# A change to a kernel

A Trainium2 kernel in Tile for eight cores. Each change is traced through the code before it is run; then its result is given, and at the end why.

## The inputs

From the reference program:

~~~python
kernel_name = 'mk_adj_resnorm_d1_adj_256_233329'
_drawn_inputs = setup_float32
def setup_float32(seed: int = 0):
    np.random.seed(seed)
    _w = jnp.asarray
    def _rec_inputs():
        import jax
        import jax.numpy as jnp
        _gk = jax.random.key(0)
        x = -0.0005207 + 1.001 * jax.random.normal(jax.random.fold_in(_gk, 1), (8, 2048, 256), jnp.float32)
        _a = jax.random.bernoulli(jax.random.fold_in(_gk, 2), 0.0078125, (8, 2048, 2048))
        _a = jnp.logical_or(_a, jnp.swapaxes(_a, -1, -2))
        _a = jnp.logical_or(_a, jnp.eye(2048, dtype=bool))
        _af = _a.astype(jnp.float32)
        _af = _af * jax.random.uniform(jax.random.fold_in(_gk, 3), (8, 2048, 2048), jnp.float32, 0.05, 1)
        adj = _af
        return x, adj
    x, adj = _rec_inputs()
    def _L0_gnn_setup():
        import math
        import jax, jax.numpy as jnp
        import numpy as np
        HIDDEN = 256
        HEADS = 8
        HEAD_DIM = HIDDEN // HEADS
        key = jax.random.key(0)
        ks = jax.random.split(key, 8)
        b, n = (2, 4096)
        node_state = jax.random.normal(ks[0], (b, n, HIDDEN), dtype=jnp.float32)
        adjacency = jax.random.uniform(ks[1], (b, n, n), dtype=jnp.float32)
        s = 1.0 / math.sqrt(HIDDEN)
        Wq = jax.random.uniform(ks[2], (HIDDEN, HIDDEN), jnp.float32, -s, s)
        Wk = jax.random.uniform(ks[3], (HIDDEN, HIDDEN), jnp.float32, -s, s)
        Wv = jax.random.uniform(ks[4], (HIDDEN, HIDDEN), jnp.float32, -s, s)
        Wo = jax.random.uniform(ks[5], (HIDDEN, HIDDEN), jnp.float32, -s, s)
        bo = jax.random.uniform(ks[6], (HIDDEN,), jnp.float32, -s, s)
        return {'node_state': node_state, 'adjacency': adjacency, 'Wq': Wq, 'Wk': Wk, 'Wv': Wv, 'Wo': Wo, 'bo': bo}
    _L0_gnn_all = _L0_gnn_setup()
    _L0_gnn_in = {k: v for k, v in _L0_gnn_all.items() if k in ('Wq', 'Wk', 'Wv', 'Wo', 'bo', )}
    del _L0_gnn_all
    return {
        "x": x,
        "adj": adj,
        "L0_gnn_Wq": _L0_gnn_in["Wq"],
        "L0_gnn_Wk": _L0_gnn_in["Wk"],
        "L0_gnn_Wv": _L0_gnn_in["Wv"],
        "L0_gnn_Wo": _L0_gnn_in["Wo"],
        "L0_gnn_bo": _L0_gnn_in["bo"],
    }
def setup_float32(seed=0):
    import zlib
    import numpy as np
    out = dict(_drawn_inputs(seed))
    spreads = {}
    factors = {}
    for name, (base, spread) in spreads.items():
        noise = np.random.default_rng([zlib.crc32(name.encode()), seed]).standard_normal(out[name].shape)
        drawn = base * np.exp(spread * noise) if base else spread * noise
        out[name] = jnp.asarray(drawn.astype(out[name].dtype))
    for name, factor in factors.items():
        out[name] = (out[name] * factor).astype(out[name].dtype)
    return out
def setup_inputs():
    return {k: jnp.asarray(v).astype(jnp.bfloat16) for k, v in setup_float32(0).items()}
~~~

## The kernel

This version passes the check below.

~~~python
from contextlib import ExitStack
import concourse.tile as tile
from concourse import bass, mybir
from concourse.masks import make_identity
F32 = mybir.dt.float32
BF16 = mybir.dt.bfloat16
ACTF = mybir.ActivationFunctionType
ALU = mybir.AluOpType
ENG = mybir.EngineType
N = 2048
D = 256
QB = 512
NCH = N // QB
NKB = 16
REC_LO, REC_HI = 2.0 ** -90, 2.0 ** 40
ADJ_HI = 2.0 ** 60
SCALE = 32.0 ** -0.5
GROUPS = [(0, 3), (3, 3), (6, 2)]
LAG = 4
LAG0 = 6
V_ACT = ()
EARLY = 18
SKIPS = ((5, 20), (9, 24), (13, 28))
NG = 18
BLOCKS = [(0, 0, 4), (1, 0, 4), (2, 0, 4), (3, 0, 2), (3, 2, 1), (3, 3, 1)]
LAST = len(BLOCKS) - 1
def input_shard_spec():
    b = ("core_a", "core_b", "hbm")
    return {"x": (b, None, None), "adj": (b, None, None)}
def kernel(tc: tile.TileContext, ins: dict, outs: list) -> None:
    nc = tc.nc
    x, adj = ins["x"], ins["adj"]
    out = outs[0]
    with ExitStack() as es:
        const = es.enter_context(tc.sbuf_pool(name="const", bufs=1))
        ms = es.enter_context(ExitStack())
        adjp = ms.enter_context(tc.sbuf_pool(name="adjp", bufs=2))
        pp = ms.enter_context(tc.sbuf_pool(name="pp", bufs=10))
        small = ms.enter_context(tc.sbuf_pool(name="small", bufs=2))
        pools = {}
        ident = const.tile([128, 128], BF16, name="ident")
        make_identity(nc, ident[:])
        V1 = const.tile([128, NKB, 8, 33], BF16, name="V1")
        nc.gpsimd.memset(V1[:, :, :, 32:33], 1.0)
        onesrow = const.tile([128, QB], BF16, name="onesrow")
        nc.vector.memset(onesrow[:], 1.0)
        bomat = const.tile([128, D], BF16, name="bomat")
        nc.gpsimd.memset(bomat[:], 0.0)
        eps = const.tile([128, 1], F32, name="eps")
        nc.gpsimd.memset(eps[:], 1e-5)
        eps6 = const.tile([128, 1], F32, name="eps6")
        nc.gpsimd.memset(eps6[:], 1e-6)
        RECS = const.tile([128, 16, 8, 1], F32, name="RECS")
        amax = const.tile([128, NCH, 8], F32, name="amax")
        good = const.tile([128, NG], BF16, name="good")
        flag = const.tile([1, 2], mybir.dt.int32, name="flag")
        xn = const.tile([128, NCH, 4, D], BF16, name="xn")
        wn = {}
        adjn = {}
        def load_x(c, eng=None):
            (eng or nc.sync).dma_start(out=xn[:, c, :, :], in_=x[0, c * QB:(c + 1) * QB, :].rearrange("(p t) c -> p t c", t=4))
        def load_w(nm):
            wn[nm] = const.tile([128, 2, D], BF16, name="wn" + nm)
            nc.sync.dma_start(out=wn[nm][:], in_=ins["L0_gnn_" + nm].rearrange("(a p) c -> p a c", p=128))
        def load_adj(qc, cs=range(4)):
            src = adj[0, qc * QB:(qc + 1) * QB, :].rearrange("(p t) k -> p t k", t=4)
            for c in cs:
                adjn[qc, c] = adjp.tile([128, 4, QB], BF16, name="adjn%d" % c, tag="adjn%d" % c)
                nc.sync.dma_start(out=adjn[qc, c][:], in_=src[:, :, c * QB:(c + 1) * QB])
        load_x(0, nc.scalar)
        load_w("Wq")
        load_w("Wk")
        load_x(1)
        load_w("Wv")
        load_adj(0, [0])
        load_x(2)
        load_adj(0, [1])
        load_x(3)
        load_adj(0, [2, 3])
        load_w("Wo")
        nc.sync.dma_start(out=bomat[0:1, :], in_=ins["L0_gnn_bo"][None, :])
        load_adj(1)
        wT = {}
        xT = const.tile([128, 2, N], BF16, name="xT")
        QT = [const.tile([128, N], BF16, name="QT%d" % g) for g in range(2)]
        KT = [const.tile([128, N], BF16, name="KT%d" % g) for g in range(2)]
        QZ = const.tile([128, 2, N], BF16, name="QZ")
        nc.gpsimd.memset(QZ[:], 0.0)
        adjT = {}
        step = [0, False]
        def copy(eng, dst, src):
            if eng == "act":
                nc.scalar.copy(dst, src)
            else:
                nc.vector.tensor_copy(out=dst, in_=src)
        def mtile(shape, dt):
            if step[1]:
                return pools["acc"].tile(shape, dt, name="acc", tag="acc")
            return pools["misc"].tile(shape, dt, name="m", tag="m")
        def weight_T(nm, eng="dve", ps=None):
            wT[nm] = const.tile([128, 2, D], BF16, name="wT" + nm)
            ps = mtile([128, 2 * QB], BF16) if ps is None else ps
            for a in range(2):
                for c in range(2):
                    nc.tensor.transpose(ps[:, c * D + a * 128: c * D + (a + 1) * 128], wn[nm][:, a, c * 128:(c + 1) * 128], ident[:])
            copy(eng, wT[nm][:].rearrange("p c d -> p (c d)"), ps[:, 0:QB])
        def x_T(c, eng="dve", ps=None):
            ps = mtile([128, 2 * QB], BF16) if ps is None else ps
            for a in range(2):
                for t in range(4):
                    nc.tensor.transpose(ps[:, a * QB + t * 128:a * QB + (t + 1) * 128], xn[:, c, t, a * 128:(a + 1) * 128], ident[:])
            copy(eng, xT[:, :, c * QB:(c + 1) * QB], ps[:].rearrange("p (a q) -> p a q", a=2))
        def proj_T(dst, nm, g, c, eng="dve", ps=None):
            ps = mtile([128, QB], F32) if ps is None else ps
            for a in range(2):
                nc.tensor.matmul(ps[:], wT[nm][:, a, g * 128:(g + 1) * 128], xT[:, a, c * QB:(c + 1) * QB],
                                 start=a == 0, stop=a == 1)
            copy(eng, dst[g][:, c * QB:(c + 1) * QB], ps[:])
            if dst is QT and g == 1:
                for j in range(2):
                    o = 64 + 32 * j
                    nc.sync.dma_start(out=QZ[o:o + 32, j, c * QB:(c + 1) * QB], in_=QT[1][o:o + 32, c * QB:(c + 1) * QB])
        def proj_V(g, c, eng="dve"):
            h0, nh = GROUPS[g]
            M = 32 * nh
            ps = mtile([128, 4, M], F32)
            for t in range(4):
                for a in range(2):
                    nc.tensor.matmul(ps[:, t, :], xT[:, a, c * QB + t * 128: c * QB + (t + 1) * 128],
                                     wT["Wv"][:, a, h0 * 32:h0 * 32 + M], start=a == 0, stop=a == 1)
            a = (V1[:, c * 4:c * 4 + 4, h0:h0 + nh, 0:32], ps[:].rearrange("p t (h d) -> p t h d", h=nh))
            if eng == "act":
                later.setdefault((step[0] + 1, "act"), []).append((0, copy, (eng,) + a))
            else:
                copy(eng, *a)
        def adj_T(qc, kp):
            if kp == 0:
                adjT[qc] = adjp.tile([128, NKB, QB], BF16, name="adjT")
            ps = mtile([128, 2, QB], BF16)
            for i in range(2):
                kb = kp * 2 + i
                c, t = kb // 4, kb % 4
                for qt in range(4):
                    nc.tensor.transpose(ps[:, i, qt * 128:(qt + 1) * 128],
                                        adjn[qc, c][:, qt, t:QB:4], ident[:])
            nc.vector.tensor_scalar(out=adjT[qc][:, kp * 2:kp * 2 + 2, :], in0=ps[:], scalar1=1e-6, scalar2=None,
                                    op0=ALU.add, op1=ALU.max, accum_out=amax[:, qc, kp:kp + 1])
        def warm(n):
            ps = mtile([128, QB], F32)
            for _ in range(n):
                nc.tensor.matmul(ps[:], onesrow[:, 0:128], onesrow[:], start=True, stop=True)
        slots = []
        first = {}
        for b, (c, t0, nt) in enumerate(BLOCKS):
            R = 4 // nt
            for g in range(3):
                first[b, g] = len(slots)
                slots += [(b, g, kb) for kb in range(0, NKB, R)]
        NS = len(slots)
        stile, ptile = {}, {}
        accs = {}
        attn_sb = {}
        def scores(i):
            b, g, kb = slots[i]
            c, t0, nt = BLOCKS[b]
            R, W = 4 // nt, nt * 128
            h0, nh = GROUPS[g]
            q0 = c * QB + t0 * 128
            s = pools["s"].tile([128, nh, R, W], F32, name="s", tag="s")
            for r in range(R):
                if g == 2:
                    for j in range(nh):
                        nc.tensor.matmul(s[:, j, r, :], KT[1][:, (kb + r) * 128:(kb + r + 1) * 128],
                                         QZ[:, j, q0:q0 + W], start=True, stop=True)
                    continue
                for j in range(nh):
                    f, o = (h0 + j) // 4, 32 * ((h0 + j) % 4)
                    nc.tensor.matmul(s[:, j, r, :], KT[f][o:o + 32, (kb + r) * 128:(kb + r + 1) * 128],
                                     QT[f][o:o + 32, q0:q0 + W], start=True, stop=True, tile_position=(o, 0))
            stile[i] = s
        def exp(i):
            b, g, kb = slots[i]
            nt = BLOCKS[b][2]
            nh = GROUPS[g][1]
            st = stile.pop(i)
            if i == NS - 1:
                ptile[i] = [pp.tile([128, nh, 2, nt * 128], BF16, name="p", tag="p") for _ in range(2)]
                for n, p in enumerate(ptile[i]):
                    nc.scalar.activation(p[:], st[:, :, 2 * n:2 * n + 2, :], ACTF.Exp, scale=SCALE)
                return
            p = pp.tile([128, nh, 4 // nt, nt * 128], BF16, name="p", tag="p")
            nc.scalar.activation(p[:].rearrange("p h r w -> p (h r w)"), st[:].rearrange("p h r w -> p (h r w)"),
                                 ACTF.Exp, scale=SCALE)
            ptile[i] = [p]
        def mult(i):
            b, g, kb = slots[i]
            c, t0, nt = BLOCKS[b]
            R, W = 4 // nt, nt * 128
            nh = GROUPS[g][1]
            R //= len(ptile[i])
            for n, p in enumerate(ptile[i]):
                k0 = kb + n * R
                a = adjT[c][:, k0:k0 + R, t0 * 128:t0 * 128 + W].unsqueeze(1).to_broadcast([128, nh, R, W])
                nc.vector.tensor_tensor(out=p[:], in0=p[:], in1=a, op=ALU.mult)
        def pv(i):
            b, g, kb = slots[i]
            nt = BLOCKS[b][2]
            R = 4 // nt
            h0, nh = GROUPS[g]
            hs, nhs, a = group_heads(b, g)
            if kb == 0 and h0 == hs:
                accs[b, a] = pools["misc" if b == LAST and g == 2 else "acc"].tile(
                    [128, nt, nhs, 33], F32, name="acc", tag="m" if b == LAST and g == 2 else "acc")
            acc = accs[b, a]
            ps = ptile.pop(i)
            for r in range(R):
                p, rp = ps[r * len(ps) // R], r % (R // len(ps))
                for j in range(nh):
                    for qt in range(nt):
                        nc.tensor.matmul(acc[:, qt, h0 - hs + j, :], p[:, j, rp, qt * 128:(qt + 1) * 128], V1[:, kb + r, h0 + j, :],
                                         start=(kb + r == 0 and h0 == hs and j == 0 and qt == 0), stop=kb + r == NKB - 1,
                                         skip_group_check=True)
        def group_heads(b, g):
            if b == LAST:
                return GROUPS[2] + (2,) if g == 2 else (0, 6, 0)
            return (0, 8, 0) if BLOCKS[b][2] == 1 else GROUPS[g] + (g,)
        def group_rec(b, g):
            c, t0, nt = BLOCKS[b]
            h0, nh, a = group_heads(b, g)
            nc.vector.reciprocal(RECS[:, c * 4 + t0:c * 4 + t0 + nt, h0:h0 + nh, :], accs[b, a][:, :, :, 32:33])
        def group_out(b, g):
            c, t0, nt = BLOCKS[b]
            h0, nh, a = group_heads(b, g)
            acc = accs.pop((b, a))
            if h0 == 0:
                attn_sb[b] = small.tile([128, nt, 8, 32], BF16, name="attn", tag="attn")
            rec = RECS[:, c * 4 + t0:c * 4 + t0 + nt, h0:h0 + nh, :]
            nc.vector.tensor_tensor(out=attn_sb[b][:, :, h0:h0 + nh, :], in0=acc[:, :, :, 0:32],
                                    in1=rec.to_broadcast([128, nt, nh, 32]), op=ALU.mult)
        def check_adj():
            ok = small.tile([128, NCH * 8], F32, name="oka", tag="oka")
            nc.vector.tensor_scalar(out=ok[:], in0=amax[:].rearrange("p c k -> p (c k)"), scalar1=ADJ_HI, scalar2=None, op0=ALU.is_le)
            nc.vector.tensor_reduce(out=good[:, 17:18], in_=ok[:], axis=mybir.AxisListType.X, op=ALU.min)
        def check_recs(t0, t1):
            n = (t1 - t0) * 8
            r = RECS[:, t0:t1, :, :].rearrange("p t h o -> p (t h o)")
            ok = small.tile([128, n], F32, name="ok", tag="ok")
            nc.vector.tensor_scalar(out=ok[:], in0=r, scalar1=REC_HI, scalar2=None, op0=ALU.is_le)
            both = good[:, 0:16] if n == 16 else ok[:]
            nc.vector.scalar_tensor_tensor(out=both, in0=r, scalar=REC_LO, in1=ok[:], op0=ALU.is_ge, op1=ALU.mult)
            if n > 16:
                nc.vector.tensor_reduce(out=good[:, 16:17], in_=ok[:], axis=mybir.AxisListType.X, op=ALU.min)
        attnT, ysb, mvs, rstds = {}, {}, {}, {}
        def attn_T(b):
            nt = BLOCKS[b][2]
            ps = mtile([128, 2, nt * 128], BF16)
            for t in range(nt):
                for a in range(2):
                    nc.tensor.transpose(ps[:, a, t * 128:(t + 1) * 128],
                                        attn_sb[b][:, t, a * 4:(a + 1) * 4, :].rearrange("p h d -> p (h d)"), ident[:])
            attnT[b] = small.tile([128, 2, nt * 128], BF16, name="attnT", tag="attnT")
            nc.vector.tensor_copy(out=attnT[b][:], in_=ps[:])
        def y_part(b, ts):
            c, t0, nt = BLOCKS[b]
            if b not in mvs:
                mvs[b] = small.tile([128, nt, 2], F32, name="mv", tag="mv")
                ysb[b] = small.tile([128, nt, D], F32, name="ysb", tag="ysb")
            ps = mtile([128, len(ts), D], F32)
            for n, t in enumerate(ts):
                nc.tensor.matmul(ps[:, n, :], ident[:], xn[:, c, t0 + t, :], start=True, stop=False)
                nc.tensor.matmul(ps[:, n, :], onesrow[:, 0:128], bomat[:], start=False, stop=False)
                for g in range(2):
                    nc.tensor.matmul(ps[:, n, :], attnT[b][:, g, t * 128:(t + 1) * 128], wT["Wo"][:, g, :],
                                     start=False, stop=g == 1)
            nc.vector.tensor_copy(out=ysb[b][:, ts[0]:ts[-1] + 1, :], in_=ps[:])
        sts = {}
        def ln_stats(b, t):
            sts[b, t] = small.tile([128, 6], F32, name="st", tag="st")
            nc.vector.bn_stats(out=sts[b, t][:], in_=ysb[b][:, t, :])
        def ln_aggr(b, t):
            nc.vector.bn_aggr(out=mvs[b][:, t, :], in_=sts.pop((b, t))[:])
        def ln_rstd(b):
            nt = BLOCKS[b][2]
            lnv = small.tile([128, nt], F32, name="lnv", tag="lnv")
            rstds[b] = small.tile([128, nt], F32, name="rstd", tag="rstd")
            nc.scalar.activation(lnv[:], mvs[b][:, :, 1], ACTF.Ln, bias=eps[:])
            nc.scalar.activation(rstds[b][:], lnv[:], ACTF.Exp, scale=-0.5)
        ress = {}
        def ln_apply(b, t):
            c, t0, nt = BLOCKS[b]
            if b not in ress:
                ress[b] = small.tile([128, nt * D + NG * (b == len(BLOCKS) - 1)], BF16, name="res", tag="res")
            res = ress[b]
            if b < len(BLOCKS) - 1:
                nc.vector.tensor_scalar(out=res[:, t * D:(t + 1) * D], in0=ysb[b][:, t, :], scalar1=mvs[b][:, t, 0:1],
                                        scalar2=rstds[b][:, t:t + 1], op0=ALU.subtract, op1=ALU.mult)
            else:
                yc = pp.tile([128, D], F32, name="yc", tag="p")
                nc.vector.tensor_scalar(out=yc[:], in0=ysb[b][:, t, :], scalar1=mvs[b][:, t, 0:1], scalar2=None, op0=ALU.subtract)
                nc.vector.tensor_scalar(out=res[:, 0:D], in0=yc[:], scalar1=rstds[b][:, t:t + 1], scalar2=None, op0=ALU.mult)
            if t < nt - 1:
                return
            last = b == len(BLOCKS) - 1
            W = nt * D + NG * last
            ev = adjp.tile([128, 8, W], BF16, name="every", tag="every")
            parts = [slice(0, 64), slice(64, 128)] if last else [slice(0, 128)]
            with tc.collective(replica_groups=[list(range(8))], shared_outs=[ev[:]], sems=len(parts)) as cc:
                for ps, recv in zip(parts, cc.sems):
                    cc.remote_dma_broadcast_einops(ev[ps], res[ps], remote_sem=recv, repeat="R p f -> S p R f")
                for ps, recv in zip(parts, cc.sems):
                    cc.wait_inc(recv, 16, acquire=[ev[ps]])
            for h, ps in enumerate(parts):
                dst = out[:, c * QB:(c + 1) * QB, :].rearrange("r (p t) c -> p r t c", t=4)[ps]
                eng = nc.scalar if h else nc.sync
                if nt == 1:
                    eng.dma_start(out=dst[:, :, t0, :], in_=ev[ps, :, 0:D])
                else:
                    for r in range(8):
                        eng.dma_start(out=dst[:, r, t0:t0 + nt, :], in_=ev[:, r, :].rearrange("p (t c) -> p t c", t=nt))
            if last:
                nc.vector.tensor_reduce(out=flag[0:1, 0:1], in_=ev[0:1, :, D:D + NG], axis=mybir.AxisListType.XY, op=ALU.min)
        tasks = []
        later = {}
        def task(due, ready, cost, fn, *a):
            tasks.append([due, ready, len(tasks), cost, fn, a])
        for c in range(1, 4):
            if c > 1:
                task(4 * c - 4, 0, 650, x_T, c)
                task(4 * c - 3, 0, 650, proj_T, KT, "Wk", 0, c)
        def vtask(due, cost, g, c, on_act):
            task(due, 0, 0 if on_act else cost, proj_V, g, c, "act" if on_act else "dve")
        for c in range(4):
            vtask(4 * c + LAG0 - 1, 600, 0, c, c in V_ACT)
        for kp in range(1, 8):
            task(2 * kp + sum(u <= 2 * kp + n for n, (u, v) in enumerate(SKIPS)), 0, 650, adj_T, 0, kp)
        f = first[0, 1]
        task(f - 5, 0, 650, proj_T, QT, "Wq", 1, 0)
        for c in range(4):
            task(f + 4 * c - (5 if c == 0 else 4), 0, 650, proj_T, KT, "Wk", 1, c)
            vtask(f + 4 * c + LAG - 2, 600, 1, c, False)
            vtask(first[0, 2] + 4 * c + LAG - 2, 450, 2, c, False)
        task(first[1, 0], 20, 480, weight_T, "Wo")
        for b in range(1, 4):
            c = BLOCKS[b][0]
            f = first[b, 0]
            for kp in range(8):
                R = 4 // BLOCKS[b][2]
                task(f + 2 * kp // R - 1, first[b - 1, 0] + LAG + 2, 610, adj_T, c, kp)
            for g in range(2):
                task(first[b, g] - 4, first[b - 1, 0] + LAG + 2, 610, proj_T, QT, "Wq", g, c)
        eng3 = {ENG.PE, ENG.Activation, ENG.DVE}
        with tc.manual_schedule(engines=eng3):
            nc.scalar.preload_act_table_set("natural_log_exp_and_others")
            with tc.psum_pool(name="pro", bufs=1) as pro:
                bank = {}
                for n in ("Wq", "xa", "xb", "Wk", "Qa", "Qb", "K", "K2"):
                    dt = F32 if n[0] in "QK" else BF16
                    bank[n] = pro.tile([128, QB if dt == F32 else 2 * QB], dt, name="pro_" + n)
                def fill(n):
                    for _ in range(n):
                        nc.tensor.matmul(bank["K2"][:], onesrow[:, 0:128], onesrow[:], start=True, stop=True)
                def proj_cols(dst, nm, n, c0, c1, eng):
                    ps = bank[n]
                    for a in range(2):
                        nc.tensor.matmul(ps[:, 0:c1 - c0], wT[nm][:, a, 0:128], xT[:, a, c0:c1], start=a == 0, stop=a == 1)
                    copy(eng, dst[0][:, c0:c1], ps[:, 0:c1 - c0])
                fill(4)
                weight_T("Wq", "act", bank["Wq"])
                for a in range(2):
                    for t in range(4):
                        nc.tensor.transpose(bank["x" + "ab"[a]][:, t * 128:(t + 1) * 128], xn[:, 0, t, a * 128:(a + 1) * 128], ident[:])
                    copy("dve", xT[:, a, 0:QB], bank["x" + "ab"[a]][:, 0:QB])
                weight_T("Wk", "act", bank["Wk"])
                proj_cols(QT, "Wq", "Qa", 0, 256, "dve")
                proj_cols(QT, "Wq", "Qb", 256, 512, "act")
                proj_cols(KT, "Wk", "K", 0, 128, "act")
                proj_cols(KT, "Wk", "K2", 128, 512, "dve")
                x_T(1, "dve", bank["Wk"])
            pools["s"] = ms.enter_context(tc.tile_pool(name="sps", bufs=2, space=bass.MemoryType.PSUM, reuse_waits="tile"))
            pools["acc"] = ms.enter_context(tc.tile_pool(name="acc", bufs=1, space=bass.MemoryType.PSUM, reuse_waits="tile"))
            pools["misc"] = ms.enter_context(tc.tile_pool(name="misc", bufs=1, space=bass.MemoryType.PSUM, reuse_waits="tile"))
            scores(0)
            adj_T(0, 0)
            step[1] = True
            weight_T("Wv")
            step[1] = False
            scores(1)
            proj_T(KT, "Wk", 0, 1)
            aT = None
            def tail_T(a):
                ps = pools["s"].tile([128, 128], BF16, name="s", tag="s")
                nc.tensor.transpose(ps[:], attn_sb[LAST][:, 0, a * 4:(a + 1) * 4, :].rearrange("p h d -> p (h d)"), ident[:])
                return ps
            npv = nm = 0
            lag = [{0: (LAG0,LAG0,LAG), 5: (LAG, 3, 2)}.get(b, (LAG,) * 3)[g] for b, g, kb in slots]
            credit = 0
            short = [any(g == 2 for b, g, kb in slots[i + 1:i + (3 if slots[i][1] == 1 else 2)]) for i in range(NS)] + [False] * (LAG + 2)
            avail = [0]
            for v in short:
                avail.append(avail[-1] + (not v))
            def work(i):
                nonlocal credit
                did = 0
                while True:
                    ready = sorted(t for t in tasks if t[1] <= i)
                    if not ready:
                        break
                    press = any(avail[max(t[0], i)] - avail[i] < m + 1 for m, t in enumerate(ready))
                    if not press and short[i]:
                        break
                    if did and ready[0][0] > i:
                        break
                    if not did and not press and credit < ready[0][3] and i >= EARLY or did == 2:
                        break
                    step[1] = did == 1 and i <= LAG0 - 2
                    t = ready[0]
                    tasks.remove(t)
                    t[4](*t[5])
                    credit -= t[3]
                    did += 1
                    step[1] = False
                    if t[4] in (attn_T, y_part):
                        b = t[5][0]
                        nt = BLOCKS[b][2]
                        h = 0
                        if t[4] is y_part:
                            ts = t[5][1]
                            h = ts[-1] + 1
                            for u in ts:
                                later.setdefault((i + 1 + u - ts[0], "pre"), []).append((335, ln_stats, (b, u)))
                                later.setdefault((i + 1 + u - ts[0], "dve"), []).append((75, ln_aggr, (b, u)))
                        if h < nt:
                            task(i + (12 if b < 2 else 1), i + (2 if b < 2 else 1), 300, y_part, b, list(range(nt))[h:h + 1])
                        else:
                            q = i + (4 if b < 4 else 3)
                            later.setdefault((q, "act"), []).append((0, ln_rstd, (b,)))
                            for u in range(nt):
                                later.setdefault((q + (b < 4) + u, "dve"), []).append((340, ln_apply, (b, u)))
                return did
            later[first[4, 0], "dve"] = [(200, check_adj, ())]
            later[first[LAST, 0] - 3, "dve"] = [(400, check_recs, (0, 14))]
            for i in range(NS + LAG + 2):
                step[0] = i
                if i < NS:
                    exp(i)
                    credit = min(max(credit, -800) + (462 if GROUPS[slots[i][1]][1] == 3 else 150), 1000)
                for cost, fn, a in later.pop((i, "act"), []):
                    fn(*a)
                if i + 2 < NS:
                    scores(i + 2)
                for cost, fn, a in later.pop((i, "pre"), []):
                    fn(*a)
                    credit -= cost
                if i < EARLY:
                    did = work(i)
                    if i < LAG0 and did < 2:
                        step[1] = True
                        warm(1)
                        step[1] = False
                n = i + 1 - len([v for v in SKIPS if v[0] <= i < v[1]])
                while nm < min(n, NS):
                    mult(nm)
                    nm += 1
                for cost, fn, a in later.pop((i, "dve"), []):
                    fn(*a)
                    credit -= cost
                if i >= EARLY:
                    did = work(i)
                n = 0
                while npv < NS and n < 2 + (npv >= first[4, 0]):
                    k = npv
                    b, g, kb = slots[k]
                    nt = BLOCKS[b][2]
                    if i < k + lag[k] or nm <= k or kb == 0 and not (nt == 1 and g) and (accs or n == 0 and k > 0 and i == k + lag[k] and i < NS):
                        break
                    pv(k)
                    npv += 1
                    n += 1
                    c, t0, nt = BLOCKS[b]
                    if kb == NKB - 4 // nt and sum(group_heads(b, g)[:2]) == sum(GROUPS[g]):
                        e = i + 1
                        later.setdefault((e, "dve" if b == LAST else "pre"), []).append((40 * nt, group_rec, (b, g)))
                        later.setdefault((e, "dve"), []).append((125 * nt, group_out, (b, g)))
                        if g == 2 and b < len(BLOCKS) - 1:
                            task(e + (12 if b < 2 else 1), e + (2 if b < 2 else 1), 150 * nt, attn_T, b)
                        break
                if i == NS + 1:
                    aT = [pp.tile([128, 128], BF16, name="aT", tag="p") for a in range(2)]
                    ps0 = tail_T(0)
                    y = pools["acc"].tile([128, 1, D], F32, name="acc", tag="acc")
                    nc.tensor.matmul(y[:, 0, :], ident[:], xn[:, BLOCKS[LAST][0], BLOCKS[LAST][1], :], start=True, stop=False)
                    nc.tensor.matmul(y[:, 0, :], onesrow[:, 0:128], bomat[:], start=False, stop=False)
                for qc, f in ((2, first[1, 0] - 2), (3, first[2, 0] - 2)):
                    if i == f:
                        load_adj(qc)
                if not did and i < NS and not short[i] and i < NS - 2:
                    warm(2)
            assert not tasks and not later, (tasks, later)
            b = len(BLOCKS) - 1
            ps1 = tail_T(1)
            nc.vector.tensor_copy(out=aT[0][:], in_=ps0[:])
            nc.tensor.matmul(y[:, 0, :], aT[0][:], wT["Wo"][:, 0, :], start=False, stop=False)
            nc.vector.tensor_copy(out=aT[1][:], in_=ps1[:])
            check_recs(14, 16)
            nc.tensor.matmul(y[:, 0, :], aT[1][:], wT["Wo"][:, 1, :], start=False, stop=True)
            ysb[b] = y
            mvs[b] = small.tile([128, 1, 2], F32, name="mv", tag="mv")
            cnt = pools["misc"].tile([128, NG], F32, name="m", tag="m")
            nc.tensor.matmul(cnt[:], onesrow[:, 0:128], good[:], start=True, stop=True)
            ln_stats(b, 0)
            ress[b] = small.tile([128, D + NG], BF16, name="res", tag="res")
            nc.vector.tensor_copy(out=ress[b][:, D:D + NG], in_=cnt[:])
            ln_aggr(b, 0)
            ln_rstd(b)
            ln_apply(b, 0)
        safe = nc.values_load(flag[0:1, 0:1], min_val=0, max_val=128)
        ms.close()
        with tc.If(safe < 128):
            true_max(tc, nc, const, adj, out, dict(QT=QT, KT=KT, V1=V1, wTo=wT["Wo"], xn=xn, ident=ident,
                                                   onesrow=onesrow, bomat=bomat, eps=eps, eps6=eps6))
def true_max(tc, nc, const, adj, out, T):
    QT, KT, V1, xn, ident = T["QT"], T["KT"], T["V1"], T["xn"], T["ident"]
    with ExitStack() as es:
        big = es.enter_context(tc.sbuf_pool(name="tm_big", bufs=1))
        sb = es.enter_context(tc.sbuf_pool(name="tm_sb", bufs=2))
        ps_s = es.enter_context(tc.psum_pool(name="tm_s", bufs=1))
        ps_t = es.enter_context(tc.psum_pool(name="tm_t", bufs=2))
        ps_a = es.enter_context(tc.psum_pool(name="tm_a", bufs=1))
        fin = big.tile([128, NCH, 4 * D], BF16, name="fin")
        fin_t = fin[:].rearrange("p c (t d) -> p (c t) d", t=4)
        xn_t = xn[:].rearrange("p c t d -> p (c t) d")
        adj_c = adj[0].rearrange("(c p t) k -> c t p k", c=NCH, t=4)
        dram = es.enter_context(tc.tile_pool(name="tm_dram", bufs=1, space=bass.MemoryType.DRAM))
        qd = dram.tile([D, N], BF16, name="qd")
        kd = dram.tile([D, N], BF16, name="kd")
        for f in range(2):
            nc.sync.dma_start(out=qd[f * 128:(f + 1) * 128, :], in_=QT[f][:])
            nc.sync.dma_start(out=kd[f * 128:(f + 1) * 128, :], in_=KT[f][:])
        with tc.For_i(0, NKB) as i:
            adj_i = adj_c[bass.ds(i // 4, 1), bass.ds(i % 4, 1), :, :].rearrange("c t p k -> p (c t k)")
            an = sb.tile([128, N], BF16, name="an")
            nc.sync.dma_start(out=an[:], in_=adj_i)
            la = sb.tile([128, N], F32, name="la")
            nc.scalar.activation(la[:].rearrange("p (c t q) -> p c t q", c=4, t=4),
                                 an[:].rearrange("p (c q t) -> p c t q", c=4, t=4), ACTF.Ln, bias=T["eps6"][:])
            at = sb.tile([128, 8, 32], BF16, name="at")
            with tc.For_i(0, 8) as h:
                qh = sb.tile([32, 128], BF16, name="qh")
                kh = sb.tile([32, N], BF16, name="kh")
                vh = sb.tile([128, NKB, 33], BF16, name="vh")
                nc.sync.dma_start(out=qh[:], in_=qd[bass.ds(h * 32, 32), bass.ds(i * 128, 128)])
                nc.sync.dma_start(out=kh[:], in_=kd[bass.ds(h * 32, 32), :])
                nc.vector.tensor_copy(out=vh[:], in_=V1[:, :, bass.ds(h, 1), :].rearrange("p k o d -> p k (o d)"))
                s = ps_s.tile([128, N], F32, name="s")
                for n in range(4):
                    nc.tensor.matmul(s[:, n * QB:(n + 1) * QB], qh[:], kh[:, n * QB:(n + 1) * QB],
                                     start=True, stop=True, tile_position=(0, 0))
                z = sb.tile([128, N], F32, name="z")
                nc.vector.scalar_tensor_tensor(out=z[:], in0=s[:], scalar=SCALE, in1=la[:], op0=ALU.mult, op1=ALU.add)
                mx = sb.tile([128, 2], F32, name="mx")
                nc.vector.tensor_reduce(out=mx[:, 0:1], in_=z[:], axis=mybir.AxisListType.X, op=ALU.max)
                nc.vector.tensor_scalar(out=mx[:, 1:2], in0=mx[:, 0:1], scalar1=-1.0, scalar2=None, op0=ALU.mult)
                p = sb.tile([128, N], BF16, name="p")
                nc.scalar.activation(p[:], z[:], ACTF.Exp, bias=mx[:, 1:2])
                pT = sb.tile([128, NKB, 128], BF16, name="pT")
                for half in range(2):
                    tp = ps_t.tile([128, 8, 128], BF16, name="tp")
                    for k in range(8):
                        kb = half * 8 + k
                        nc.tensor.transpose(tp[:, k, :], p[:, kb * 128:(kb + 1) * 128], ident[:])
                    nc.vector.tensor_copy(out=pT[:, half * 8:half * 8 + 8, :], in_=tp[:])
                acc = ps_a.tile([128, 33], F32, name="acc")
                for kb in range(NKB):
                    nc.tensor.matmul(acc[:], pT[:, kb, :], vh[:, kb, :], start=kb == 0, stop=kb == NKB - 1)
                rec = sb.tile([128, 1], F32, name="rec")
                nc.vector.reciprocal(rec[:], acc[:, 32:33])
                nc.vector.tensor_scalar(out=at[:, bass.ds(h, 1), :].rearrange("p o d -> p (o d)"), in0=acc[:, 0:32], scalar1=rec[:], scalar2=None, op0=ALU.mult)
            tp = ps_t.tile([128, 2, 128], BF16, name="tp")
            aT = sb.tile([128, 2, 128], BF16, name="aT")
            for a in range(2):
                nc.tensor.transpose(tp[:, a, :], at[:, a * 4:(a + 1) * 4, :].rearrange("p h d -> p (h d)"), ident[:])
            nc.vector.tensor_copy(out=aT[:], in_=tp[:])
            xr = sb.tile([128, D], BF16, name="xr")
            nc.vector.tensor_copy(out=xr[:], in_=xn_t[:, bass.ds(i, 1), :].rearrange("p o c -> p (o c)"))
            y = ps_a.tile([128, D], F32, name="y")
            for g in range(2):
                nc.tensor.matmul(y[:], aT[:, g, :], T["wTo"][:, g, :], start=g == 0, stop=False)
            nc.tensor.matmul(y[:], ident[:], xr[:], start=False, stop=False)
            nc.tensor.matmul(y[:], T["onesrow"][:, 0:128], T["bomat"][:], start=False, stop=True)
            st = sb.tile([128, 6], F32, name="st")
            mv = sb.tile([128, 2], F32, name="mv")
            nc.vector.bn_stats(out=st[:], in_=y[:])
            nc.vector.bn_aggr(out=mv[:], in_=st[:])
            rs = sb.tile([128, 2], F32, name="rs")
            nc.scalar.activation(rs[:, 0:1], mv[:, 1:2], ACTF.Ln, bias=T["eps"][:])
            nc.scalar.activation(rs[:, 1:2], rs[:, 0:1], ACTF.Exp, scale=-0.5)
            nc.vector.tensor_scalar(out=fin_t[:, bass.ds(i, 1), :].rearrange("p o c -> p (o c)"), in0=y[:],
                                    scalar1=mv[:, 0:1], scalar2=rs[:, 1:2], op0=ALU.subtract, op1=ALU.mult)
        for c in range(NCH):
            ev = big.tile([128, 8, 4 * D], BF16, name="tm_ev%d" % c)
            with tc.collective(replica_groups=[list(range(8))], shared_outs=[ev[:]], sems=1) as cc:
                (recv,) = cc.sems
                cc.remote_dma_broadcast_einops(ev[:], fin[:, c, :], remote_sem=recv, repeat="R p f -> S p R f")
                cc.wait_inc(recv, 16, acquire=[ev[:]])
            for r in range(8):
                nc.sync.dma_start(out=out[r, c * QB:(c + 1) * QB, :].rearrange("(p t) c -> p t c", t=4),
                                  in_=ev[:, r, :].rearrange("p (t c) -> p t c", t=4))
~~~

## The check

Each version is built for the chip and then run in the instruction-level simulator with its race detector on. The run must end, and the outputs must be finite and agree with the reference within bounds. A version can fail by a data race, a semaphore race, a deadlock, NaN or inf, wrong values, a read of memory that it has not written, or a refusal by the build. The simulator fills memory that was never written with NaN and refuses most reads of bytes that still belong to an earlier tile. Tile gives a tile its slot at its first write; tiles of one tag take their slots in the order in which the code first writes them, while other ready work may be reordered; a deadlock over slots is found when the kernel is built.

## Change 1, to the kernel above

~~~diff
--- before.py
+++ after.py
@@ -17,10 +17,10 @@
 SCALE = 32.0 ** -0.5
 GROUPS = [(0, 3), (3, 3), (6, 2)]
 LAG = 4
-LAG0 = 6
-V_ACT = ()
-EARLY = 18
-SKIPS = ((5, 20), (9, 24), (13, 28))
+LAG0 = 5
+V_ACT = (1, 2)
+EARLY = 6
+SKIPS = ()
 NG = 18
 BLOCKS = [(0, 0, 4), (1, 0, 4), (2, 0, 4), (3, 0, 2), (3, 2, 1), (3, 3, 1)]
 LAST = len(BLOCKS) - 1
@@ -334,9 +334,9 @@
         for kp in range(1, 8):
             task(2 * kp + sum(u <= 2 * kp + n for n, (u, v) in enumerate(SKIPS)), 0, 650, adj_T, 0, kp)
         f = first[0, 1]
-        task(f - 5, 0, 650, proj_T, QT, "Wq", 1, 0)
+        task(f - 4, 0, 650, proj_T, QT, "Wq", 1, 0)
         for c in range(4):
-            task(f + 4 * c - (5 if c == 0 else 4), 0, 650, proj_T, KT, "Wk", 1, c)
+            task(f + 4 * c - (4 if c == 0 else 4), 0, 650, proj_T, KT, "Wk", 1, c)
             vtask(f + 4 * c + LAG - 2, 600, 1, c, False)
             vtask(first[0, 2] + 4 * c + LAG - 2, 450, 2, c, False)
         task(first[1, 0], 20, 480, weight_T, "Wo")
~~~

### Trace

1. Hunks in order.
 - Constants: `LAG0` 6→5 (pv lag of block 0 groups 0 and 1, due of group-0 V tasks, limit of the acc detour). `V_ACT` gets chunks 1 and 2, whose `proj_V` copies go to ScalarE one step later. `EARLY` 18→6 (where `work(i)` sits relative to `mult`). `SKIPS` is emptied (mult no longer held back, adj_T dues lose their offset).
 - Tasks: `QT` group 1 and `KT` group 1 chunk 0 are due at f-4 = 12 rather than 11. Tags m and acc, and tiles V1, adjT, QT and KT, are concerned. No shape changes.

2. Dues with f = first[0,1] = 16, sorted by due and then list index: adj_T kp1 (2); x_T 2, V chunk 0, adj_T kp2 (4); K chunk 2 (5); adj_T kp3 (6); x_T 3, V chunk 1, adj_T kp4 (8); K chunk 3 (9); adj_T kp5 (10); V chunk 2, adj_T kp6, QT1, K1 chunk 0 (12); adj_T kp7 (14). `vtask(4 * c + LAG0 - 1` gives 4, 8, 12, 16. All are ready at 0.

3. How many tasks run per step? `if did and ready[0][0] > i: break` admits a second task only when its due is at or before i. For i < 6 the credit test is skipped, so one task always runs. Trips: step 0 adj_T kp1 (next due is 4, break); step 1 x_T 2; step 2 V chunk 0; step 3 adj_T kp2 (next due 5); step 4 K chunk 2 (next due 6); step 5 adj_T kp3 (next due 8). kp0 was built before the loop.

4. Does QK keep up? `scores(i + 2)` at step 6 needs K chunk 2, issued at step 4. Chunk 3 is first needed by scores(12) at step 10; step 5 leaves x_T 3 first in the queue, followed below. Chunk 1 was projected before the loop.

5. Does mult keep up? With `SKIPS` empty, `n = i + 1`, so step i issues mult(i), reading `adjT[c][:, k0:k0 + R, ...]` with k0 = i and R = 1. For i < 6 `work(i)` precedes it; from 6 it follows. mult(2) has kp1 from step 0, mult(4) has kp2 from step 3, and mult(6) has kp3 from step 5. These close.

6. Steps 6 to 8. Step 6: mult(6), then work; the third entry (due 8) has avail 2 < 3, so press holds and x_T 3 runs; V chunk 1 is due 8 > 6, break. Step 7: mult(7), then press again and V chunk 1 runs; adj_T kp4 is due 8 > 7, break. Step 8: n = 9, so mult(8) is issued with k0 = 8. Only afterwards does work(8) issue adj_T kp4, which writes `kp * 2:kp * 2 + 2`, blocks 8 and 9. mult(8) therefore reads block 8 of adjT[0] with no earlier writer.

7. Could anything else have written it? adjT[0] comes from `adjp.tile` at kp 0 and only `tensor_scalar` in adj_T writes it; kp0 to kp3 fill blocks 0 to 7. No memset covers it, and it is the first adjT tile, with no predecessor in its slot. Tile takes dependencies from trace order, so the later kp4 write is ordered after the read rather than before it. The bytes hold the NaN fill, and p becomes NaN on VectorE.

8. The pattern repeats: step 8 runs adj_T kp4, step 9 K chunk 3 (just in time for scores(12)), and step 10 mult(10) precedes adj_T kp5.

9. Deferred V copy: is V1 ready for pv? V chunk 1 runs at step 7 and its ACT copy opens step 8; pv(4) belongs to step 9 and follows. For slot m, the next adj_T transpose at step 8 needs the ACT copy, which sits behind exp(8); its scores(8) was issued at step 6. No cycle appears there.

10. Weighing: the read in step 6 does not depend on engine timing, because the Python order fixes it on every schedule. It precedes pv(8) and the normalisation of the first block. It is a read of never-written memory by nature, but the memory holds NaN, so NaN in the product is the expected first report; a direct unwritten-read report is the alternative. Failure is forecast, by NaN.

Verdict before the run: it produces NaN or inf (chance of passing: 4 in 100).

### Result

The version read memory that it had not written, or went out of bounds.

~~~text
concourse.bass_interp.WorkerFailure: Worker process crashed during simulation: 1 (exit code 1), 2 (exit code 1), 3 (exit code 1), 4 (exit code 1), 5 (exit code 1), 6 (exit code 1), 7 (exit code 1), 8 (exit code 1)
Worker 1 raised RuntimeError: Attempt to read data for sbuf tensor adjT_237 (id: 37) accessed memory that's uninitialized
(The other workers' errors are in this exception's `raised`, and on stderr.)
~~~

## Trying a fix

Step 6 found this fault: `adjT_237`, reported as uninitialized, is adjT[0], whose block 8 mult(8) reads before kp4 is issued. From `EARLY = 6` onward, work follows mult, so each `adj_T` due must be one step earlier. That repair keeps all four new constants.

~~~diff
--- before.py
+++ after.py
@@ -333,5 +333,5 @@
             vtask(4 * c + LAG0 - 1, 600, 0, c, c in V_ACT)
         for kp in range(1, 8):
-            task(2 * kp + sum(u <= 2 * kp + n for n, (u, v) in enumerate(SKIPS)), 0, 650, adj_T, 0, kp)
+            task(2 * kp + sum(u <= 2 * kp + n for n, (u, v) in enumerate(SKIPS)) - 1, 0, 650, adj_T, 0, kp)
         f = first[0, 1]
         task(f - 4, 0, 650, proj_T, QT, "Wq", 1, 0)
~~~

The new dues put kp1, kp2, kp3 at steps 0, 1, 5 and kp4 to kp7 at steps 6, 9, 10, 13, each before its mult. K chunk 3 stays at step 9, in time for scores(12). V chunk 1 moves to step 8 and V chunk 2 stays at step 11; their ScalarE copies open steps 9 and 12, before pv(4) and pv(8). The risk is a slot wait or a later due that the first fault hid; none appears in the count. Chance of passing: 90 in 100.

The patched version passed the check.

The run confirms that the dues close the read with all four constants kept, though it was not run on a chip. It is a cure: kp4 to kp7 are issued before the multiplications that read them. "each `adj_T` due must be one step earlier" is too wide: kp1 to kp3 already ran before their `mult`, in steps 0, 3 and 5, where `work` still precedes it. Their shift only puts kp2 ahead of x_T 2 and V chunk 0. No other place needs mending.

## Why change 1 failed

A read traced before its writer is not ordered after that writer, because Tile takes a dependency from the order in which the code issues the accesses; it finds unwritten bytes where nothing has written them before. The rule comes from the code's order and the message.

In the first kernel `EARLY = 18` put `work` ahead of `mult` through step 17, and `SKIPS` held `mult` back.

A chip would be harmed too: the multiplication would use stale SBUF contents.

The trace in hindsight. The cause was right but the kind of report was not. Steps 6 and 7 decided it, and both hold on the order of the code.

Step 10 is false in "NaN in the product is the expected first report": the simulator stopped at the read itself. For the same reason "p becomes NaN" in step 7 was never reached in the run.

The lag change of step 1 and the dues and trips of steps 2 to 5 recount correctly. Step 8's second read, `mult(10)` before kp5, also follows from the code, but no run shows it. The finding of step 9 that the deferred V copy causes no fault gets support from the patched version, which keeps `V_ACT = (1, 2)` but issues V chunk 1 at step 8 rather than 7; it is no proof for the chip.

To carry over. When a change moves a producer's work call behind its consumer within a step, recheck every due: a due equal to the consuming step then lets the producer run too late, although the queue may still run it early, as it did kp3. So simulate the queue for every block consumed after the switch: blocks 6 and 7 were written in time here, and block 8 was not.
